# A change to a kernel

A Trainium2 kernel in raw Bass. Each change is traced through the code before it is run; then its result is given, and at the end why.

## The inputs

From the reference program:

~~~python
kernel_name = 'mk_early_fusion_embed_d1_tok_img768_r4_a48635'
~~~

The reference program's inputs, by name, type and shape:

~~~text
x: float32 [64, 3, 64, 64]
x_txt: int32 [64, 32]
fside_BS_position: float32 [64, 32]
fside_BS_age: float32 [64, 32]
itok_BS_0_3: int32 [64, 32]
L0_tok_gamma: float32 [768]
L0_tok_beta: float32 [768]
L0_tok_W_proj: float32 [192, 768]
L0_tok_b_proj: float32 [192]
L0_txt_token_emb: float32 [8000, 192]
L0_txt_seg_emb: float32 [4, 192]
L0_txt_w_age: float32 [1, 191]
L0_txt_b_age: float32 [1, 191]
L0_txt_w0_age: float32 [1, 1]
L0_txt_b0_age: float32 [1, 1]
L0_txt_w_abs: float32 [1, 191]
L0_txt_b_abs: float32 [1, 191]
L0_txt_w0_abs: float32 [1, 1]
L0_txt_b0_abs: float32 [1, 1]
L0_txt_alpha_age: float32 []
L0_txt_alpha_abs: float32 []
L0_txt_alpha_seg: float32 []
L0_attn_bm_in_w: float32 [384, 192]
L0_attn_bm_in_b: float32 [384]
L0_attn_bm_out_w: float32 [192, 192]
L0_attn_bm_out_b: float32 [192]
L0_attn_m_in_w: float32 [768, 192]
L0_attn_m_conv_w: float32 [384, 4]
L0_attn_m_conv_b: float32 [384]
L0_attn_m_xproj_w: float32 [44, 384]
L0_attn_m_dt_w: float32 [384, 12]
L0_attn_m_dt_b: float32 [384]
L0_attn_m_A_log: float32 [384, 16]
L0_attn_m_D: float32 [384]
L0_attn_m_out_w: float32 [192, 384]
L0_attn_ln_g: float32 [192]
L0_attn_ln_b: float32 [192]
L0_ffn_router_w: float32 [8, 192]
L0_ffn_Wg: float32 [8, 768, 192]
L0_ffn_Wu: float32 [8, 768, 192]
L0_ffn_Wd: float32 [8, 192, 768]
~~~

## The kernel

This version passes the check below. Parts that the changes do not touch are left out, as marked.

~~~python
from contextlib import ExitStack
import math
import concourse.bass as bass
from concourse import mybir
F32 = mybir.dt.float32
BF16 = mybir.dt.bfloat16
I32 = mybir.dt.int32
ALU = mybir.AluOpType
ACT = mybir.ActivationFunctionType
AX = mybir.AxisListType
B, L, LI, LT = 64, 48, 16, 32
D, DI, NS, R = 192, 384, 16, 12
KH = D // 2
PD = 768
CB = 8
NCH = B // CB
T = CB * L
NT = T // 128
NC = DI // 128
NG = 4
GN = NS // NG
UD = NG * NC
U2 = 2 * UD
# ... lines 24 to 26 left out
KC = 3
EPS = 1e-5
E, HF = 8, 768
NTOK = B * L
NTT = NTOK // 128
NJ = 2 * NTT + E - 1
XW = D + E
# ... lines 34 to 48 left out
def build_mamba(nc, a, dram, ident, logits, sem):
    with ExitStack() as ctx:
# ... lines 51 to 99 left out
        xT = sb("xT", [KH + 1, 2, CB, L])
# ... lines 101 to 109 left out
        brep = sb("brep", [128, NG, GN, T])
        crep = sb("crep", [128, NG, GN, T])
# ... lines 112 to 114 left out
        x1 = sb("x1", [128, NT, D])
        h2 = sb("h2", [128, NT, D])
        x3 = sb("x3", [128, NT, D])
# ... lines 118 to 131 left out
        py = pb("py", [128, 512])
# ... lines 133 to 144 left out
        bc_out = sem("b_c_rows_stored")
        brep_in = [sem(f"b_spread{i}") for i in range(NG)]
        crep_in = [sem(f"c_spread{i}") for i in range(NG)]
# ... lines 148 to 169 left out
        fv = Steps(sem("front_dve"), "pstat paggr pneg res1 res2 res3 clamp img txt1 txt2 txt3 hstat haggr x1")
        fp = Steps(sem("front_pool"), "scaled theta turn round")
        fa = Steps(sem("front_act"), "lnp rsp sin lin lnh rsh")
        dv = Steps(sem("dir_dve"), "m w1 r dt")
        ds = Steps(sem("dir_act"), "silu x0 exp0 x1 exp1 ln")
        qv = Steps(sem("back_dve"), "stat aggr stat3 aggr3")
        qp = Steps(sem("back_pool"), "norm gain h2 x3")
        qa = Steps(sem("back_act"), "ln rs ln3 rs3")
        FJOBS = [("xT0", 1), ("xT1", 1)]
        for d in range(2):
            x, z = ([(f"xz{d}_{NC * i + o}", 1) for o in range(NC)] for i in range(2))
            conv = [(f"cv{d}_{o}", 1) for o in range(NC)]
            rest = [(f"bc{d}", 1)] + [(f"dt{d}_{o}", 1) for o in range(NC)]
# ... lines 183 to 227 left out
        def pool_keep(gp, c):
            gp.wait_ge(fv.sem, fv.after("x1", c))
            wait(gp, hb_ok, c)
            gp.tensor_tensor(hb_next[:], h_new[:], ln_b[:].unsqueeze(1).to_broadcast([128, NT, D]), ALU.add).then_inc(hb_next_ok, 1)
        def pool_kept(gp, c):
            gp.wait_ge(hb_next_ok, c + 1)
            wait(gp, qp.sem, qp.after("h2", c - 1))
            alone(gp)
            gp.tensor_copy(hb[:], hb_next[:]).then_inc(hb_ok, 1)
        def act_keep(act, c):
            act.wait_ge(fv.sem, fv.after("x1", c))
            wait(act, qfree, QJ * (c - 1) + 2)
            act.activation(x1[:], x1_new[:], ACT.Copy).then_inc(x1_ok, 1)
# ... lines 241 to 297 left out
        def act_sin(act, c):
            act.wait_ge(fv.sem, fv.after("paggr", c))
            wait(act, fv.sem, fv.after("img", c - 1))
# ... lines 301 to 310 left out
        def dve_embed(v, c):
            v.wait_ge(img_ps, c + 1)
            wait(v, fv.sem, fv.after("img", c - 1))
# ... lines 314 to 317 left out
            wait(v, fv.sem, fv.after("x1", c - 1))
# ... lines 319 to 339 left out
            wait(v, fv.sem, fv.after("x1", c - 1))
# ... lines 341 to 358 left out
        def pe_xT(pe, c):
            pe.wait_ge(fv.sem, fv.after("x1", c))
            for k in range(2):
                p = job_start(pe, f"xT{k}", c)
                for t in range(NT):
                    mm = pe.transpose(p[0:KH, 128 * t:128 * t + 128], x1_new[:, t, k * KH:(k + 1) * KH], ident[:])
                mm.then_inc(jsem(f"xT{k}", "full"), 1)
        def act_xT(act, c):
# ... lines 367 to 369 left out
            for k in range(2):
                p = job_wait(act, f"xT{k}", c)
                act.activation(xT[0:KH, k, :, 0:LI], p[0:KH, 0:128].rearrange("p (b l) -> p b l", b=CB), ACT.Copy)
                o = act.activation(xT[0:KH, k, :, LI:L], p[0:KH, 128:T].rearrange("p (b l) -> p b l", b=CB), ACT.Copy)
                o.then_inc(jsem(f"xT{k}", "free"), 1)
        def pe_xz(pe, c, d, tiles):
            if tiles[0] == 0:
                job_read(pe, "xT1", c)
            for o in tiles:
                p = job_start(pe, f"xz{d}_{o}", c)
                for k in range(2):
                    rows = KH + k
                    mm = pe.matmul(p[:, 0:T], wxz[0:rows, d, k, 128 * o:128 * o + 128], xT[0:rows, k].rearrange("p b l -> p (b l)"), start=(k == 0), stop=(k == 1))
# ... lines 383 to 395 left out
        def pe_conv(pe, c, d, tiles):
            for o in tiles:
                job_read(pe, f"xz{d}_{o}", c)
                p = job_start(pe, f"cv{d}_{o}", c)
                for k in range(KC + 1):
                    at = k if d == 0 else 2 * KC - k
                    mm = pe.matmul(p[:, 0:T], tap_diag[:, o, k, :], xc[:, o, :, at:at + L], start=(k == 0), stop=(k == KC))
# ... lines 403 to 408 left out
        def act_silu(act, c, d):
            e = 2 * c + d
            act.preload_act_table_set("silu_and_others")
            if not isinstance(c, int) or c < NCH:
                job_read(act, f"cv{d}_0", c)
                wait(act, y_ok, UD * (e - 1))
# ... lines 415 to 424 left out
        def pe_bc(pe, c, d):
            e = 2 * c + d
            pe.wait_ge(ds.sem, ds.after("silu", e))
            for o in range(1, NC):
                job_read(pe, f"cv{d}_{o}", c)
            p = job_start(pe, f"bc{d}", c)
            for i in range(NC):
                mm = pe.matmul(p[0:2 * NS + R, 0:T], xpw[:, i, :], u[:, d, i, :], start=(i == 0), stop=(i == NC - 1))
            mm.then_inc(jsem(f"bc{d}", "full"), 1)
        def act_bc(act, c, d):
            e = 2 * c + d
            p = job_wait(act, f"bc{d}", c)
            wait(act, bc_out, 16 * e)
            act.activation(proj[:], p[0:2 * NS + R, 0:T], ACT.Copy).then_inc(jsem(f"bc{d}", "free"), 1)
        def sp_bc(sp, c, d):
            e = 2 * c + d
            job_read(sp, f"bc{d}", c)
            alone(sp)
            for ng in range(NG):
# ... lines 444 to 447 left out
            sp.dma_start(dram["bc"][d], proj[0:2 * NS, :]).then_inc(bc_out, 16)
        def pe_dt(pe, c, d, tiles):
            job_read(pe, f"bc{d}", c)
# ... lines 451 to 453 left out
        def act_dt(act, c, d, tiles):
            e = 2 * c + d
            if tiles[0] == 0:
                wait(act, dbu_ok, UD * (e - 1))
                act.wait_ge(ds.sem, ds.after("silu", e))
# ... lines 459 to 464 left out
            step = min(tiles[0], 1)
            act.activation(ea[:, part], dtu[:, d, part], ACT.Abs).then_inc(ds.sem, 1)
            act.wait_ge(ds.sem, ds.after(f"x{step}", e))
# ... lines 468 to 482 left out
        def sp_spread(sp, c, d, ng, which):
            e = 2 * c + d
            wait(sp, bc_out, 16 * (e + 1))
            alone(sp)
            last_use = UD * (e - 1) + UD - NG + ng + 1
# ... lines 488 to 492 left out
            dst, landed, at = (brep, brep_in, 0) if which == "B" else (crep, crep_in, NS)
            src = dram["bc"][d, at + GN * ng:at + GN * ng + GN, :].rearrange("n t -> (n t)").partition_broadcast(128)
            sp.dma_start(dst[:, ng].rearrange("p n t -> p (n t)"), src).then_inc(landed[ng], 16)
        def unit(w):
            d, r = divmod(w, UD)
            o, ng = divmod(r, NG)
# ... lines 499 to 539 left out
        def pe_sum(pe, c, w):
# ... lines 541 to 548 left out
            if ng == NG - 1:
                mm = pe.matmul(py[:, 0:T], skip_diag[:, o, :], u[:, d, o, :], start=False, stop=True)
            mm.then_inc(y_ok, 1)
        def act_y(act, c, d, o):
            wait(act, qfull, QJ * (c - 1) + 2)
            act.wait_ge(filled, 32)
            act.wait_ge(y_ok, U2 * c + UD * d + NG * (o + 1))
# ... lines 556 to 568 left out
        def pe_out(pe, c, tiles):
            pe.wait_ge(gated, NC * (2 * c + 2))
            wait(pe, qfree, QJ * c + tiles[0] // 2)
            for t in tiles:
                at = D * (t % 2)
                for i in range(2 * NC):
                    pe.matmul(pq[:, at:at + D], yg[:, i // NC, i % NC, 128 * t:128 * t + 128], w2t[:, i % NC, :], start=(i == 0), stop=False)
                mm = pe.matmul(pq[:, at:at + D], ones[0:1, :], outb[:], start=False, stop=True)
            mm.then_inc(qfull, 1)
        def dve_out(v, c, tiles):
# ... lines 579 to 583 left out
            v.tensor_tensor(h2[:, tiles[0]:tiles[0] + n, :], pq[:, 0:n * D].rearrange("p (t k) -> p t k", k=D), x1[:, tiles[0]:tiles[0] + n, :], ALU.add).then_inc(qfree, 1)
        def dve_stat(v, c):
            v.wait_ge(qfree, QJ * c + 2)
            for t in range(NT):
                o = v.bn_stats(qst[:, t, :], h2[:, t, :])
# ... lines 589 to 599 left out
        def norm_h2(eng, c):
            eng.wait_ge(qa.sem, qa.after("rs", c))
            alone(eng)
            for t in range(NT):
                o = eng.tensor_scalar(h2[:, t, :], h2[:, t, :], qmv[:, t, 0:1], qrs[:, 1, t:t + 1], ALU.subtract, ALU.mult)
            o.then_inc(qp.sem, 1)
            eng.wait_ge(qp.sem, qp.after("norm", c))
            eng.tensor_tensor(h2[:], h2[:], ln_g[:].unsqueeze(1).to_broadcast([128, NT, D]), ALU.mult).then_inc(qp.sem, 1)
            eng.wait_ge(qp.sem, qp.after("gain", c))
            eng.wait_ge(hb_ok, c + 1)
            eng.tensor_tensor(h2[:], h2[:], hb[:], ALU.add).then_inc(qp.sem, 1)
        def dve_stat3(v, c):
            v.wait_ge(qp.sem, qp.after("h2", c))
            for t in range(NT):
                o = v.bn_stats(qst[:, t, :], h2[:, t, :])
            o.then_inc(qv.sem, 1)
            v.wait_ge(qv.sem, qv.after("stat3", c))
# ... lines 617 to 625 left out
        def norm_x3(eng, c):
            eng.wait_ge(qa.sem, qa.after("rs3", c))
# ... lines 628 to 630 left out
            for t in range(NT):
                o = eng.tensor_scalar(x3[:, t, :], h2[:, t, :], qmv[:, t, 0:1], qrs[:, 1, t:t + 1], ALU.subtract, ALU.mult)
            o.then_inc(qp.sem, 1)
        def sp_store(sp, c, what):
            if what == "h2":
                sp.wait_ge(qp.sem, qp.after("h2", c))
            else:
                sp.wait_ge(qp.sem, qp.after("x3", c))
            alone(sp)
            rows, src, done = (dram["out"], h2, h2_out) if what == "h2" else (dram["x3"][:, 0:D], x3, x3_out)
            sp.dma_start(rows_of(rows, c), src[:]).then_inc(done, 16)
        def rows_of(table, c):
            return table[0:NTOK, :].rearrange("(c p t) d -> c p t d", c=NCH, t=NT)[bass.ds(c, 1)].rearrange("a p t d -> p (a t) d")
        def pe_x3T(pe, c, k):
            pe.wait_ge(qp.sem, qp.after("x3", c))
            wait(pe, qfree, QJ * c + 2 + k)
            if k == 0:
                pe.wait_ge(img_sb, min(c + 3, NCH) if isinstance(c, int) else c + 3)
            for t in range(NT):
                mm = pe.transpose(pq[0:KH, 128 * t:128 * t + 128], x3[:, t, k * KH:(k + 1) * KH], ident[:])
            mm.then_inc(qfull, 1)
        def act_x3T(act, c, k):
            act.wait_ge(qfull, QJ * c + 3 + k)
            if k == 0:
                act.wait_ge(fv.sem, fv.after("clamp", min(c + 2, NCH - 1) if isinstance(c, int) else c + 2))
# ... lines 656 to 684 left out
                if len(dst.shape) == 2 and len(src.shape) == 3:
                    src = src.rearrange("p a k -> p (a k)")
                sp.dma_start(dst, src).then_inc(w_in if i >= FOLDED else fold_in, 16)
                if i == FOLDED - 1:
                    sp_load(sp, 0)
        def pool_setup(gp):
            gp.memset(ones[:], 1.0)
            gp.memset(ident[:], 0.0).then_inc(set_pool, 1)
            gp.memset(spare, 0.0).then_inc(set_pool, 1)
            gp.wait_ge(set_pool, 2)
            gp.affine_select(out=ident[:], in_=ident[:], compare_op=ALU.not_equal, fill=1.0, base=0, pattern=[[-1, 128]], channel_multiplier=1).then_inc(set_pool, 1)
        def dve_setup(v):
            v.memset(xc[:].rearrange("p o b l -> p (o b l)"), 0.0)
            v.memset(zero_cols[:], 0.0)
            v.memset(xT[KH:KH + 1].rearrange("p k b l -> p (k b l)"), 1.0)
            v.memset(eps[:], EPS)
            v.memset(halfpi[:], math.pi / 2)
            v.memset(mask[:], 1.0).then_inc(set_dve, 1)
            v.wait_ge(set_dve, 1)
            for q in range(4):
                o = v.memset(mask[LT * q:LT * q + 5, :], 0.0)
            o.then_inc(set_dve, 1)
            v.wait_ge(set_dve, 2)
            v.wait_ge(w_in, LOADED)
            v.tensor_scalar(am[:], alpha[:, 0:2], mask[:], None, ALU.mult)
            v.wait_ge(set_pool, 3)
            for o in range(NC):
                v.tensor_scalar(skip_diag[:, o, :], ident[:], dskip[:, o:o + 1], None, ALU.mult)
                for k in range(KC + 1):
                    v.tensor_scalar(tap_diag[:, o, k, :], ident[:], cw[:, o, k:k + 1], None, ALU.mult)
            for k in range(PD // 128):
                v.tensor_scalar(gw[:, k, :], projT[:, k, :], tgam[:, k:k + 1], None, ALU.mult)
                o = v.tensor_scalar(betas[:, k, :], ones[:], tbet[:, k:k + 1], None, ALU.mult)
            o.then_inc(set_dve, 1)
            v.wait_ge(set_act, 9)
            v.tensor_scalar(aneg[:], aneg[:], -1.0, None, ALU.mult).then_inc(set_dve, 1)
        def pe_setup(pe):
            pe.wait_ge(fold_in, 16 * FOLDED)
            i = 0
            for d in range(2):
                for k in range(2):
                    for h in range(2):
                        for j in range(2):
                            mm = pe.matmul(banks[i][0:KH + k, 0:DI], bm_in[:, d, j, KH * k:KH * (k + 1) + k], inT[:, j, DI * h:DI * h + DI], start=(j == 0), stop=(j == 1))
                        mm.then_inc(set_pe, 1)
                        i += 1
            pe.wait_ge(w_in, LOADED)
            pe.wait_ge(set_dve, 3)
            pe.wait_ge(set_act, 8)
            for k in range(PD // 128):
                pe.matmul(pf[1][:, 0:D], ones[:], gw[:, k, :], start=(k == 0), stop=(k == PD // 128 - 1))
            for k in range(PD // 128):
                pe.matmul(pf[0][:, 0:D], betas[:, k, :], projT[:, k, :], start=(k == 0), stop=False)
            pe.matmul(pf[0][:, 0:D], ones[0:1, :], projb, start=False, stop=True).then_inc(set_pe, 1)
            pe_img(pe, 0)
            for i in range(NC):
                for j in range(2):
                    mm = pe.matmul(banks[i][:, 0:D], outw[:, j, 128 * i:128 * i + 128], bmoT[:, j, :], start=(j == 0), stop=(j == 1))
            mm.then_inc(set_pe, 1)
        def act_setup(act):
            act.preload_act_table_set("natural_log_exp_and_others")
            i = 0
            for d in range(2):
                for k in range(2):
                    for h in range(2):
                        act.wait_ge(set_pe, i + 1)
                        act.activation(wxz[0:KH + k, d, k, DI * h:DI * h + DI], banks[i][0:KH + k, 0:DI], ACT.Copy).then_inc(set_act, 1)
                        i += 1
            act.wait_ge(w_in, LOADED)
            act.activation(aneg[:], aneg[:], ACT.Exp).then_inc(set_act, 1)
            act.wait_ge(set_pe, 9)
            act.activation(proj_sum[:], pf[1][:, 0:D], ACT.Copy)
            act.activation(proj_bias[:], pf[0][:, 0:D], ACT.Copy).then_inc(set_act, 1)
        def act_w2t(act):
            act.wait_ge(set_pe, 10)
            for i in range(NC):
                op = act.activation(w2t[:, i, :], banks[i][:, 0:D], ACT.Copy)
            op.then_inc(set_act, 1)
        def set_up(eng):
            eng.wait_ge(set_dve, 4)
# ... lines 765 to 783 stand in the diff
                    if 0 <= at + w < U2:
                        slots[at + w] += [(s, chunk, k) for s in names]
            spread = [[] for _ in range(U2)]
            for d in range(2):
                for which, at in SPREAD.items():
                    for ng in range(NG):
                        w = UD * d + at + ng
                        if w >= 0:
                            spread[w].append(("spread", c, (d, ng, which)))
# ... lines 793 to 802 stand in the diff
                            taken[w - U2].append((step, c - 1, (d, o)))
# ... lines 804 to 811 stand in the diff
                put(FRONT, 0, c + 1, 0)
                put(DIR, UD, c + 1, 0)
                put(DIR, U2, c + 1, 1)
            for w in range(U2):
                if w + AHEAD < U2:
                    yield "ahead", c, w + AHEAD
                elif not last:
                    yield "ahead", c + 1, w + AHEAD - U2
                yield "scan", c, w
                if w + 1 < U2:
                    yield "decay", c, w + 1
                elif not last:
                    yield "decay", c + 1, 0
                yield from spread[w]
                if w:
                    yield "sum", c, w - 1
                elif not first:
                    yield "sum", c - 1, U2 - 1
                yield from taken[w]
# ... lines 831 to 843 stand in the diff
            for which, at in SPREAD.items():
                for ng in range(NG):
                    if at + ng < 0:
                        yield "spread", 0, (0, ng, which)
            for w in range(AHEAD):
                yield "ahead", 0, w
            yield "decay", 0, 0
            yield from [step for step in direction if step[0] in gates]
            yield from in_order({w: DIR[w] for w in DIR if w < 0}, 0, 1)
        def epilogue():
            c = NCH - 1
            yield "sum", c, U2 - 1
            yield "y_out", c, (1, NC - 1)
            yield "gate", c, (1, NC - 1)
            yield from in_order(BACK, c, 0)
        def at_start(c):
            return isinstance(c, int) and c == 0
        def at_end(c):
            return isinstance(c, int) and c == NCH - 1
        def run(eng, steps, plan_steps):
            for what, c, k in plan_steps:
                if what in steps:
                    steps[what](eng, c, k)
        def program(eng, steps):
            run(eng, steps, early())
            if "folded" in steps:
# ... lines 870 to 880 stand in the diff
            sp_setup(sp)
            sp.wait_ge(set_pool, 3)
            sp.dma_start(dram["x3"][NTOK:NTOK + 128, :], spare).then_inc(filled, 16)
            sp.dma_start(dram["out"][NTOK:NTOK + 128, :], spare[:, 0:D]).then_inc(filled, 16)
            program(sp, {
                "load": lambda e, c, k: sp_load(e, c),
                "h2": lambda e, c, k: sp_store(e, c, "h2"),
                "x3": lambda e, c, k: sp_store(e, c, "x3"),
                "bc_store": lambda e, c, d: sp_bc(e, c, d),
                "spread": lambda e, c, k: sp_spread(e, c, *k),
            })
            sp.wait_ge(h2_out, 16 * NCH)
            sp.wait_ge(x3_out, 16 * NCH)
            sp.wait_ge(filled, 32)
        @block.gpsimd
        def _(gp):
            pool_setup(gp)
            pool_rows(gp, 0)
            gp.wait_ge(w_in, LOADED)
            program(gp, {
                "rows": lambda e, c, k: pool_rows(e, c),
                "phase": lambda e, c, k: (pool_phase(e, c), None if at_start(c) else whole_turns(e, c)),
                "keep": lambda e, c, k: pool_keep(e, c),
                "kept": lambda e, c, k: pool_kept(e, c),
                "ahead": pool_input,
                "gate": lambda e, c, k: pool_gate(e, c, *k),
                "h2": lambda e, c, k: None if at_end(c) else norm_h2(e, c),
                "x3": lambda e, c, k: None if at_end(c) else norm_x3(e, c),
            })
        @block.scalar
        def _(act):
            act_setup(act)
            program(act, {
                "folded": act_w2t,
# ... lines 915 to 921 stand in the diff
                "z2_out": lambda e, c, d: act_xz(e, c, d, (5,)),
                "conv0_out": act_conv,
                "silu": act_silu, "bc_out": act_bc,
                "dt01_out": lambda e, c, d: act_dt(e, c, d, (0, 1)),
                "dt2_out": lambda e, c, d: act_dt(e, c, d, (2,)),
                "softplus": act_log,
                "decay": act_decay,
                "y_out": lambda e, c, k: act_y(e, c, *k),
                "rs": lambda e, c, k: act_rs(e, c),
                "rs3": lambda e, c, k: act_rs3(e, c),
                "x3T0_out": lambda e, c, k: act_x3T(e, c, 0),
                "x3T1_out": lambda e, c, k: act_x3T(e, c, 1),
            })
        @block.vector
        def _(v):
            dve_setup(v)
            program(v, {
                "phase": lambda e, c, k: (dve_patch_stats(e, c), whole_turns(e, c) if at_start(c) else None),
                "reduce": lambda e, c, k: dve_reduce(e, c),
                "embed": lambda e, c, k: dve_embed(e, c),
                "x1": lambda e, c, k: dve_x1(e, c),
                "steps": dve_steps,
                "scan": dve_scan,
                "out01_add": lambda e, c, k: dve_out(e, c, (0, 1)),
                "out2_add": lambda e, c, k: (dve_out(e, c, (2,)), dve_stat(e, c)),
                "h2": lambda e, c, k: norm_h2(e, c) if at_end(c) else None,
                "stat3": lambda e, c, k: dve_stat3(e, c),
                "x3": lambda e, c, k: norm_x3(e, c) if at_end(c) else None,
                "logits": lambda e, c, k: dve_router(e, c),
            })
        @block.tensor
        def _(pe):
            pe_setup(pe)
            program(pe, {
                "img": lambda e, c, k: pe_img(e, c),
                "xT": lambda e, c, k: pe_xT(e, c),
                "x01": lambda e, c, d: pe_xz(e, c, d, (0, 1)),
                "x2": lambda e, c, d: pe_xz(e, c, d, (2,)),
                "z01": lambda e, c, d: pe_xz(e, c, d, (3, 4)),
                "z2": lambda e, c, d: pe_xz(e, c, d, (5,)),
                "conv0": lambda e, c, d: pe_conv(e, c, d, (0,)),
                "conv12": lambda e, c, d: pe_conv(e, c, d, (1, 2)),
                "bc": pe_bc,
                "dt01": lambda e, c, d: pe_dt(e, c, d, (0, 1)),
                "dt2": lambda e, c, d: pe_dt(e, c, d, (2,)),
                "sum": pe_sum,
                "out01": lambda e, c, k: pe_out(e, c, (0, 1)),
                "out2": lambda e, c, k: pe_out(e, c, (2,)),
                "x3T0": lambda e, c, k: pe_x3T(e, c, 0),
                "x3T1": lambda e, c, k: pe_x3T(e, c, 1),
                "router": lambda e, c, k: pe_router(e, c),
            })
def build_experts(nc, a, dram, ident, logits, sem):
    with ExitStack() as ctx:
        def sb(name, shape, dt=F32):
            return ctx.enter_context(nc.sbuf_tensor(name, shape, dt))
        def pb(name, shape, dt=F32):
            return ctx.enter_context(nc.psum_tensor(name, shape, dt))
        w13 = sb("w13", [KH, E, 2, 2 * HF])
        wd = sb("wd", [128, E, HF // 128, D])
        dest = sb("dest", [128, NTT], I32)
        dest_hi = sb("dest_hi", [128, NTT], I32)
        dest_lo = sb("dest_lo", [128, NTT], I32)
        hi = sb("hi", [128, NTT], BF16)
        lo = sb("lo", [128, NTT], BF16)
        col_i = sb("col_i", [128, 128], I32)
        col = sb("col", [128, 128], BF16)
        spare_i = sb("spare_i", [128, 1], I32)
        spare_f = sb("spare_f", [128, 1])
        tri = sb("tri", [128, 128])
        every = sb("every", [128, 128])
        rev_i = sb("rev_i", [128, E], I32)
        rev = sb("rev", [128, E])
        tile_i = sb("tile_i", [128, NJ], I32)
        tile_f = sb("tile_f", [128, NJ])
        tile_b = sb("tile_b", [128, NJ], BF16)
        cand = sb("cand", [128, NTT, E])
        cand2 = sb("cand2", [128, 2, NTT, E])
        pick = sb("pick", [128, 2, NTT, E])
        left = sb("left", [128, NTT, E])
# ... lines 1002 to 1067 left out
        y_out = [sem(f"rows_scattered{b}") for b in range(2)]
# ... lines 1069 to 1076 left out
        def pool_gather(gp, j, b, r):
# ... lines 1078 to 1086 left out
            gp.indirect_dma_start(xs[:, b, :], None, dram["x3"], bass.IndirectOffsetOnAxis(ap=yidx[:, r:r + 1], axis=0)).then_inc(xs_in[b], 16)
# ... lines 1088 to 1128 left out
        def dve_y(v, j, b, n):
            v.wait_ge(y_ps, j + 1)
            wait(v, y_out[b], 16 * n)
            v.wait_ge(wt_ok, j + 1)
            v.tensor_scalar(ys[:, b, :], yps[:, 0:D], yweight[:, b:b + 1], None, ALU.mult).then_inc(y_sb, 1)
        def dve_idx(v, j, b, n, r):
            wait(v, y_out[b], 16 * (n - 1))
# ... lines 1136 to 1141 left out
        def pool_y(gp, j, b, n, r):
            gp.wait_ge(y_sb, j + 1)
            alone(gp)
            wait(gp, y_out[1 - b], 16 * (n + b))
            if not isinstance(n, int):
                alone(gp)
            gp.indirect_dma_start(dram["out"], bass.IndirectOffsetOnAxis(ap=yidx[:, r:r + 1], axis=0), ys[:, b, :], None, compute_op=ALU.add).then_inc(y_out[b], 16)
        def owner_of(pe, j):
            return pe.value_load(owner[0:1, bass.ds(j, 1)], min_val=0, max_val=E - 1)
        rv = Steps(sem("routing_dve"), "max0 eq0 cand0 best0 pick0 left max1 eq1 cand1 best1 pick1 both diff "
                   "totals cum tiles0 tiles1 tiles2 ends starts excl off map s slots slot in_tile at_row in_tile_b at_row_b "
# ... lines 1153 to 1156 left out
        def dve_route(v):
# ... lines 1158 to 1200 left out
            turn(v, v.tensor_reduce(slot_f[:], cand2[:], AX.X, ALU.add), "slots")
# ... lines 1202 to 1230 left out
        def all_tiles(eng, step, last):
            for j in range(HEAD):
                step(j, j % 2, j // 2, j % 4)
            with eng.Fori(0, (NJ - HEAD - 1) // 4) as i:
                for r in range(4):
                    step(4 * i + HEAD + r, r % 2, 2 * i + (HEAD + r) // 2, (HEAD + r) % 4)
            last(LAST, LAST % 2, LAST // 2, LAST % 4)
        @block.sync
        def _(sp):
# ... lines 1240 to 1245 left out
            rows = dram["x3"][0:NTOK, D:XW].rearrange("(c p t) e -> c p t e", c=NCH, t=NT)
            for c in range(NCH):
                sp.dma_start(rows[c], row_w[:, NT * c:NT * c + NT, :]).then_inc(weights_out, 16)
# ... lines 1249 to 1253 left out
            for b in range(2):
                sp.wait_ge(y_out[b], 16 * (NJ // 2 + 1 - b))
            sp.wait_ge(xs_in[1], 16 * ((NJ + 1) // 2))
        @block.gpsimd
        def _(gp):
# ... lines 1259 to 1262 left out
            gp.iota(dest[:], pattern=[[128 * NT, NCH], [1, NT]], base=0, channel_multiplier=NT)
# ... lines 1264 to 1266 left out
            gp.wait_ge(weights_out, 16 * NCH)
# ... lines 1268 to 1273 left out
            def last(j, b, n, r):
                pool_y(gp, j - 1, 1 - b, n - 1 + b, (r - 1) % 4)
                pool_y(gp, j, b, n, r)
            all_tiles(gp, tile, last)
        @block.scalar
        def _(act):
# ... lines 1280 to 1286 left out
            def last(j, b, n, r):
                act_gate(act, j)
                act_hT(act, j, b)
            all_tiles(act, tile, last)
        @block.vector
        def _(v):
# ... lines 1293 to 1303 left out
            def last(j, b, n, r):
                turned(j, b, n)
                dve_y(v, j, b, n)
            all_tiles(v, tile, last)
        @block.tensor
        def _(pe):
# ... lines 1310 to 1336 left out
            with pe.Fori(0, (NJ - HEAD - 1) // 4) as i:
# ... lines 1338 to 1344 left out
def fusion_block(nc, a, out):
    dram = {
        "x3": nc.dram_tensor("x3_scratch", [NTOK + 128, XW], F32, kind="Internal").ap(),
        "bc": nc.dram_tensor("b_c_rows", [2, 2 * NS, T], F32, kind="Internal").ap(),
# ... lines 1349 to 1357 left out
def lay_out(f):
    import numpy as np
    def rows(x, p):
        x = x.reshape(-1, p, *x.shape[1:])
        return np.moveaxis(x, 1, 0).reshape(p, -1)
    patches = f["x"].reshape(B, 3, 4, 16, 4, 16).transpose(0, 2, 4, 3, 5, 1).reshape(NCH, 128, PD)
    def texts(x):
        return x.reshape(NCH, 2, 128)
    xpw = f["L0_attn_m_xproj_w"].T
    row = lambda n: f[n].reshape(1, -1)
    column = lambda n, p: rows(f[n].reshape(-1, 1), p)
    a = {
        "p_tok": patches,
        "p_T": patches.reshape(NCH, 128, PD // 128, 128).transpose(0, 3, 2, 1).reshape(NCH, 128, PD),
# ... lines 1372 to 1377 left out
        "projT": rows(f["L0_tok_W_proj"].T, 128), "tgam": column("L0_tok_gamma", 128), "tbet": column("L0_tok_beta", 128),
        "projb": row("L0_tok_b_proj"),
        "bm_in": rows(np.concatenate([f["L0_attn_bm_in_w"], f["L0_attn_bm_in_b"].reshape(-1, 1)], 1), KH), "inT": rows(f["L0_attn_m_in_w"].T, KH),
        "outw": rows(f["L0_attn_m_out_w"], KH), "bmoT": rows(f["L0_attn_bm_out_w"].T, KH),
        "xpw_bc": rows(xpw[:, R:], 128).reshape(128, NC, 2 * NS), "xpw_dt": rows(xpw[:, :R], 128).reshape(128, NC, R),
        "dtw": f["L0_attn_m_dt_w"].T, "dtb": column("L0_attn_m_dt_b", 128),
        "cw": rows(f["L0_attn_m_conv_w"], 128), "cb": column("L0_attn_m_conv_b", 128),
        "dskip": column("L0_attn_m_D", 128), "a_log": rows(f["L0_attn_m_A_log"], 128),
        "outb": row("L0_attn_bm_out_b"), "ln_g": row("L0_attn_ln_g"), "ln_b": row("L0_attn_ln_b"),
        "rw": rows(f["L0_ffn_router_w"].T, KH),
# ... lines 1388 to 1391 left out
def kernel(**inputs):
    import numpy as np
    import concourse.bacc as bacc
    from concourse.bass_utils import run_bass_kernel_spmd
# ... lines 1396 to 1401 left out
    y = np.asarray(r.results[0]["out_tokens"])[:NTOK].reshape(NCH, 128, NT, D)
    image = y[:, :, 0].reshape(NCH, CB, LI, D)
    text = y[:, :, 1:].transpose(0, 2, 1, 3).reshape(NCH, CB, LT, D)
    return np.concatenate([image, text], 2).reshape(B, L, D)
~~~

## The check

Each version is built for the chip and then run in the instruction-level simulator with its race detector on. The run must end, and the outputs must be finite and agree with the reference within bounds. A version can fail by a data race, a semaphore race, a deadlock, NaN or inf, wrong values, a read of memory that it has not written, or a refusal by the build. The simulator fills memory that was never written with NaN and refuses most reads of bytes that still belong to an earlier tile. The race detector takes semaphore waits and drains, with what follows from them, as order. Queue order serves between TensorE's matmuls and transposes, except in the row-tile case below; on another engine it does not order a compute instruction's write after an earlier compute instruction's read, whatever the distance. It also counts as data races, when nothing orders them, two engines on one PSUM bank and 32-partition quadrant, reads included; two matmuls from different row tiles of one tiling mode into one bank and quadrant; and two Pool instructions in which different Q7 cores both read or both write the same 16 partitions, the cores being counted from each operand's start partition. A wait on an engine's compute instruction covers its earlier compute instructions. Most reads of SBUF or PSUM bytes last written under another tensor's name are refused, padding included.

## Change 1, to the kernel above

~~~diff
--- before.py
+++ after.py
@@ -765,19 +765,19 @@
             eng.wait_ge(set_act, 11)
             eng.wait_ge(set_pool, 3)
             eng.wait_ge(w_in, LOADED)
-        FRONT = {0: ["load", "rows"], 1: ["phase"], 3: ["reduce"], 5: ["sin"], 6: ["img"],
-                 7: ["embed", "embed_rs"], 8: ["x1"], 9: ["xT", "xT_out"]}
-        DIR = {-2: ["x01"], -1: ["x01_out"], 0: ["x2", "conv0", "x2_out", "conv0_out"], 1: ["conv12", "silu"],
-               3: ["bc", "bc_out"], 4: ["bc_store", "dt01", "dt01_out"], 5: ["dt2"], 6: ["dt2_out", "softplus"],
-               7: ["z01", "z01_out"], 8: ["steps", "z2", "z2_out"]}
-        BACK = {3: ["out01"], 4: ["out01_add", "out2"], 5: ["out2_add"], 6: ["rs"], 7: ["h2"],
-                9: ["stat3", "rs3"], 10: ["x3"], 16: ["x3T0"], 18: ["x3T0_out", "x3T1"], 20: ["x3T1_out"],
+        FETCH = {14: ["load"], 16: ["rows"], 22: ["phase"]}
+        FRONT = {2: ["reduce"], 6: ["sin"], 7: ["img", "embed", "embed_rs"], 9: ["x1"], 10: ["xT", "xT_out"]}
+        DIR = {-1: ["x01", "x01_out"], 0: ["x2", "conv0", "x2_out", "conv0_out"], 1: ["conv12"], 2: ["silu"],
+               4: ["bc", "bc_out"], 5: ["bc_store", "dt01", "dt01_out"], 6: ["dt2"], 7: ["dt2_out", "softplus"],
+               8: ["z01", "z01_out"], 9: ["steps", "z2", "z2_out"]}
+        BACK = {3: ["out01"], 4: ["out01_add"], 5: ["out2"], 6: ["out2_add"], 7: ["rs"], 8: ["h2"],
+                10: ["stat3", "rs3"], 11: ["x3"], 16: ["x3T0"], 18: ["x3T0_out", "x3T1"], 20: ["x3T1_out"],
                 21: ["router"], 23: ["logits"]}
-        KEEP = 6
-        KEPT = 12
+        KEEP = {6: ["keep"], 8: ["keep_x1"], 12: ["kept"]}
         TAKEN = NG
+        GATES = [[TAKEN + 2] * NC, [TAKEN + 2, TAKEN + 2, TAKEN + 1]]
         SPREAD = {"B": -6, "C": -3}
-        def plan(c, first, last):
+        def plan(c, first, last, fetch):
             slots = [[] for _ in range(U2)]
             def put(stage, at, chunk, k):
                 for w, names in stage.items():
@@ -793,10 +793,10 @@
                         elif not last:
                             spread[w + U2].append(("spread", c + 1, (d, ng, which)))
             taken = [[] for _ in range(U2)]
-            for step, at in (("y_out", TAKEN), ("gate", TAKEN + 1)):
+            for step in ("y_out", "gate"):
                 for d in range(2):
                     for o in range(NC):
-                        w = UD * d + NG * o + at
+                        w = UD * d + NG * o + (TAKEN if step == "y_out" else GATES[d][o])
                         if w < U2:
                             taken[w].append((step, c, (d, o)))
                         elif not first:
@@ -804,8 +804,11 @@
             put(DIR, 0, c, 1)
             if not first:
                 put(BACK, 0, c - 1, 0)
-            slots[KEEP].append(("keep", c, 0))
-            slots[KEPT].append(("kept", c, 0))
+            put(KEEP, 0, c, 0)
+            if first:
+                put({0: FETCH[14] + FETCH[16], 1: FETCH[22]}, 0, 1, 0)
+            if fetch:
+                put(FETCH, 0, c + 2, 0)
             if last:
                 slots[UD + 2].append(("silu", c + 1, 0))
             else:
@@ -831,13 +834,13 @@
                 yield from slots[w]
         def in_order(stage, c, k):
             return [(s, c, k) for w in sorted(stage) for s in stage[w]]
-        EARLY = {w: FRONT[w] for w in FRONT if w < 6}
         def early():
-            for step in in_order(EARLY, 0, 0):
-                if step[0] not in ("load", "rows"):
-                    yield step
+            yield "phase", 0, 0
+            yield "reduce", 0, 0
+            yield "sin", 0, 0
         def prologue():
-            yield from (step for step in in_order({w: FRONT[w] for w in FRONT if w not in EARLY}, 0, 0) if step[0] != "img")
+            for step in ("embed", "embed_rs", "x1", "xT", "xT_out"):
+                yield step, 0, 0
             gates = ("z01", "z01_out", "z2", "z2_out")
             direction = list(in_order(DIR, 0, 0))
             yield from [step for step in direction if step[0] not in gates]
@@ -870,11 +873,12 @@
                 steps["folded"](eng)
             set_up(eng)
             run(eng, steps, prologue())
-            run(eng, steps, plan(0, True, False))
-            run(eng, steps, plan(1, False, False))
-            with eng.Fori(2, NCH - 1) as c:
-                run(eng, steps, plan(c, False, False))
-            run(eng, steps, plan(NCH - 1, False, True))
+            run(eng, steps, plan(0, True, False, True))
+            run(eng, steps, plan(1, False, False, True))
+            with eng.Fori(2, NCH - 2) as c:
+                run(eng, steps, plan(c, False, False, True))
+            run(eng, steps, plan(NCH - 2, False, False, False))
+            run(eng, steps, plan(NCH - 1, False, True, False))
             run(eng, steps, epilogue())
         @block.sync
         def _(sp):
@@ -915,7 +919,7 @@
                 "sin": lambda e, c, k: act_sin(e, c),
                 "embed_rs": lambda e, c, k: act_embed_rs(e, c),
                 "xT_out": lambda e, c, k: act_xT(e, c),
-                "keep": lambda e, c, k: act_keep(e, c),
+                "keep_x1": lambda e, c, k: act_keep(e, c),
                 "x01_out": lambda e, c, d: act_xz(e, c, d, (0, 1)),
                 "x2_out": lambda e, c, d: act_xz(e, c, d, (2,)),
                 "z01_out": lambda e, c, d: act_xz(e, c, d, (3, 4)),
~~~

### Trace

1. The hunks in order:
 - Schedule tables: load/rows/phase move from `FRONT` to `FETCH` (14, 16, 22). `DIR` stages move a slot later, except that slots 0 and conv12 stay and x01 goes from -2 to -1. In `BACK`, `out2` moves from 4 to 5, `out2_add` to 6, `rs` to 7, `h2` to 8, `stat3` and `rs3` to 10, `x3` to 11. `keep` splits into Pool `keep` (6) and ACT `keep_x1` (8).
 - `taken`: `gate` gets `GATES` offsets 6 and a last 5; `y_out` keeps `TAKEN`.
 - Plan body: `put(KEEP...)`, a first-plan fetch of chunk 1, and a fetch of c+2.
 - `early` and `prologue`: explicit lists.
 - `program`: `fetch` argument; loop ends at `NCH - 2`; plan NCH-2 is peeled.
 - ACT dictionary key: `keep` becomes `keep_x1`.

2. Do the fetch trips cover each chunk once? NCH = 8. Chunk 0 comes from setup, where load and rows are issued, and `early`. Plan 0 fetches chunk 1 (slots 0 and 1) and chunk 2. Plan 1 fetches 3. The loop c = 2..5 fetches 4..7. Plans 6 and 7 fetch nothing. Each chunk is fetched once, so the count closes.

3. Does the `fv` step order survive? The order is phase, reduce, embed, x1 per chunk. In plan 0: phase 1 at slot 1, reduce 1 at 2, embed 1 at 7, x1 of 1 at 9, phase 2 at 22. Plan 1 has reduce 2 at slot 2. The sequence within the semaphore is the old one. Closed by `FRONT = {2: ["reduce"], ... 9: ["x1"]` with `22: ["phase"]`.

4. `early` and `prologue`: the old filter gave phase, reduce, sin, then embed, embed_rs, x1, xT, xT_out. The new lists give the same. `DIR` stages below zero now hold only -1, with x01 and x01_out, and the prologue still yields them for (0, 1).

5. PE job order: per direction x01, x2, conv0, conv12, bc, dt01, dt2, z01, z2, as before. Around the front: z2 of (c, 1) at 9, xT of c+1 at 10, x01 of (c+1, 0) at 12 - 1 = 11. That is the same order as before.

6. Spreads: for d=1 `bc_store` is at slot 5 and the first B spread at 12 - 6 = 6. For (c+1, 0) the store is at 17 and the spread at 18. `wait(sp, bc_out, 16 * (e + 1))` is met by an earlier SP step.

7. Gates: offsets give slots 6, 10, 14, 18, 22 and 25. The last lands in slot 1 of the next plan, ahead of `out01` at 3, which needs `pe.wait_ge(gated, NC * (2 * c + 2))`. The epilogue still supplies only (1, 2). This closes.

8. Next, the moved `out2`. The printed waits name it through `qfull`: per chunk `pe_out` increments once for `out01` and once for `out2`, and `act_x3T` waits for `QJ * c + 3 + k`, so count `QJ * c + 2` is `out2` of chunk c. `act_y` begins with `wait(act, qfull, QJ * (c - 1) + 2)`: any y_out of chunk c waits for `out2` of c-1. In plan c the first y_out, (c, (0, 0)), has w = 0 + 0 + TAKEN = 4. `out2` of c-1 is now at slot 5. Is this inversion harmless, with PE free to run ahead of ACT?

9. ACT order in plan 1, slot 4. The generator yields ahead, scan, decay, spread, sum, `yield from taken[w]`, then `yield from slots[w]`. So ACT issues decay(1, 5), then y_out(1, (0, 0)), then `bc_out` of (1, 1) from `DIR[4]`. The y_out waits for qfull >= QJ * 0 + 2 = 2.

10. PE order in plan 1. Slot 3: sum(1, 2), `out01` of chunk 0, after which qfull = 1. Slot 4: sum(1, 3), then `bc` of (1, 1). It waits for silu of (1, 1), ACT slot 2, already issued. Slot 5: sum(1, 4), then slots[5]. The list is filled by `put(DIR, 0, c, 1)` before `put(BACK, 0, c - 1, 0)`, so it reads bc_store, dt01, dt01_out, then out2. PE therefore issues `dt01` before `out2`.

11. Does `dt01` wait for ACT? `pe_dt` begins with `job_read(pe, f"bc{d}", c)`. The body of `job_read` is left out. Its uses fix its meaning: `sp_bc` calls it before reading `proj`, and `pe_bc` calls it on the conv jobs before reading `u`; `proj` is written only by `act_bc`, whose increment is `.then_inc(jsem(f"bc{d}", "free"), 1)`. `pe_dt` must have that copy, so the wait is on ACT's `bc_out` of (1, 1).

12. Following the cycle: ACT stands at y_out(1, (0, 0)) until qfull = 2. qfull = 2 comes from `out2` of chunk 0 on PE. PE stands before it at `dt01` of (1, 1), until ACT has run `bc_out` of (1, 1). ACT has that step behind its y_out in slot 4. Neither engine passes: each queue is issued in program order, and the Trainium skill (PSUM page) gives ScalarE a strict FIFO and has MATMULs start in program order. A wait blocks what follows it.

13. Could another increment of `qfull` free ACT? Before plan 1 slot 3 no BACK step has run (`if not first`), and the next incrementers, `x3T0` and later, are behind `out2`. Printed increments come only from `pe_out` and `pe_x3T`, with the router later still. Could the wait be skipped? The `wait` helper is left out; used with `c - 1` bases, it can drop only chunk 0, where the value QJ * (-1) + 2 names a chunk that does not exist. For c = 1 the value is 2 and real.

14. The old tables as a comparison: `bc_out` was at slot 3, before y_out at slot 4, and slots[4] was bc_store, dt01, dt01_out, out01_add, out2. y_out was already ahead of `out2` within the slot, but no path returned to ACT behind it. Moving `bc_out` to 4 closes the loop, and moving `out2` to 5 leaves it behind `dt01` as before.

15. Remaining places, briefly. `keep_x1` at slot 8 follows `out2_add` at 6, which supplies its qfree count, and precedes x1(c+1) at 9. Whether embed(c+1) at 7 waits on `x1_ok` is in left-out lines. `pe_x3T` of c-1 needs `img_sb` of chunk c+1, whose img is at 7, before 16. `act_x3T` needs clamp of c+1, at 2. Whether the early fetches share memory with the router's transposes cannot be seen. None of these is reached before plan 1 slot 4.

16. Weighing: the cycle ACT y_out(1, (0, 0)) → PE out2(0) → PE dt01(1, 1) → ACT bc_out(1, 1) → ACT y_out holds on every schedule, since each link is a wait or a program order. It is met in plan 1, before any possible fault from the unseen sharing in later slots. Plan 0 has no such wait and should run through. The forecast is a hang in the second chunk.

Verdict before the run: it deadlocks (chance of passing: 4 in 100).

### Result

The version deadlocked.

~~~text
DeadlockException: Deadlock detected!
simulate(): machine quiescent with 13 timeline(s) still parked — deadlock:
  Core 0: ACT waits for PE, PE waits for ACT.
  The program has branches, so an instruction said to be still to come may never run.
  Core 0: ACT is stuck at I-2696 (EventSemaphore, just before kernel.py:558): back_filled (Sem134) is 1 and must be >= 2. PE I-6981 (Matmult, kernel.py:576) would add 1, but comes 15 instructions after I-6962, where PE is stuck; 23 more instructions would add to it.
  Core 0: PE is stuck at I-6962 (EventSemaphore, just before kernel.py:548): y_evacuated (Sem124) is 6 and must be >= 7. ACT I-2698 (Activation, kernel.py:558) would add 1, but comes 2 instructions after I-2696,
~~~

## Trying a fix

ACT is stuck in `act_y`, before kernel.py:558: `back_filled` is 1 and must be 2. Steps 8 and 9 name that wait: y_out(1, (0, 0)) in slot 4 needs `out2` of chunk 0. PE is stuck before kernel.py:548, in `pe_sum`: `y_evacuated` is 6, the three tiles of each direction of chunk 0, and must be 7. The seventh is this same y_out. In slot 5 PE issues sum(1, 4), the first of the next tile in `py`, before anything in `slots[5]`, so before `out2` at its new place, `5: ["out2"]`. That sum, not `dt01`, closes the ring first; the message is cut after ACT I-2696. A repair by order must issue `out2` after `out01` and before sum(1, 4), for example in slot 4. That also puts it ahead of `dt01`. Moving `y_out` later would leave the sum waiting; dropping its wait could expose `yg` still being read.

~~~diff
--- before.py
+++ after.py
@@ -771,5 +771,5 @@
                4: ["bc", "bc_out"], 5: ["bc_store", "dt01", "dt01_out"], 6: ["dt2"], 7: ["dt2_out", "softplus"],
                8: ["z01", "z01_out"], 9: ["steps", "z2", "z2_out"]}
-        BACK = {3: ["out01"], 4: ["out01_add"], 5: ["out2"], 6: ["out2_add"], 7: ["rs"], 8: ["h2"],
+        BACK = {3: ["out01"], 4: ["out01_add", "out2"], 6: ["out2_add"], 7: ["rs"], 8: ["h2"],
                 10: ["stat3", "rs3"], 11: ["x3"], 16: ["x3T0"], 18: ["x3T0_out", "x3T1"], 20: ["x3T1_out"],
                 21: ["router"], 23: ["logits"]}
~~~

In slot 4 PE issues sum(1, 3), `bc` and `out2`. `bc` needs `silu` from ACT slot 2, and `out2` needs `out01_add`, which DVE issues in slot 4; neither should need ACT past its y_out. Then `qfull` reaches 2, y_out runs, and sum(1, 4) and `bc_out` follow. The order in the loop and the peeled plans is the same. The risk is a second fault in the earlier fetches or the later `keep_x1`, whose waits are partly left out. Chance of passing: 82 in 100.

The patched version passed the check.

The run confirms that `out2` in slot 4 ends the deadlock; the patched version was not run on a chip. The patch cures the fault by order alone and adds no wait. It gives up only the move of `out2` to slot 5, keeping `out2_add` at 6. The try's remark that `yg` could still be read without the wait in `act_y` is a guess at left-out lines. Hunks that no run tested alone are not proven.

## Why change 1 failed

The rule comes from the code and the message: a blocked wait holds its queue, so a step that frees a stalled engine has to stand ahead of every wait in its own queue that only work behind that stall can meet. The wait of `pe_sum` on `y_evacuated` is in left-out lines; the message shows it. Before the change `out2` stood in `slots[4]`, and the plan yields all of `slots[4]` before the sum of slot 5. A chip would hang too, since these are the same semaphore waits on in-order queues.

The trace in hindsight. Step 8 decided it: y_out in slot 4 waits for an `out2` now in slot 5. The other half of the reported cycle was missed.

Step 12 is false: "PE stands before it at `dt01` of (1, 1)". PE stands at sum(1, 4), which step 10 listed and passed without testing its wait. Step 16 repeats the wrong link.

Step 14's "Moving `bc_out` to 4 closes the loop" can hold only for its own cycle through `dt01`. The patched version keeps `bc_out` at 4 and passes.

Step 1 is false in a detail that does not matter here: it says the `DIR` stages move a slot later and does not list `x01_out` as an exception, but `x01_out` stays at -1.

Step 11 rests on the left-out body of `job_read`. Its cycle through `dt01` is likely real but lies behind sum(1, 4), so the run never reached it; the patched version lacks it, with `out2` ahead of `dt01`. Step 15's "None of these is reached before plan 1 slot 4" is false: plan 0 already runs `keep_x1` at slot 8, embed of chunk 1 at slot 7 and the early fetches. Step 15's doubts about embed and the early fetches end harmlessly under the check.

To carry over. When a stage moves to a later slot of a shared schedule, list every wait on its semaphore, then test each step its engine now issues before it, the `sum` yielded ahead of `slots[w]` included, for a wait that the stalled engine can meet only behind its own stalled wait.
